# Reordering of start-up weight preparation, a fused first pair of dt projections, and the drain of the last two pipeline steps

A Trainium2 kernel in raw Bass, reviewed for correctness before it was run.

## The reference

~~~python
import numpy as np
import jax
import jax.numpy as jnp
def _softmax(x, axis=-1):
    return jax.nn.softmax(x, axis=axis)
def _gelu(x):
    return jax.nn.gelu(x, approximate=True)
def _silu(x):
    return jax.nn.silu(x)
def _sigmoid(x):
    return jax.nn.sigmoid(x)
def _layernorm(x, axis=-1, eps=1e-05):
    m = jnp.mean(x, axis=axis, keepdims=True)
    v = jnp.var(x, axis=axis, keepdims=True)
    return (x - m) / jnp.sqrt(v + eps)
def _scatter_add(tgt, idx, src, axis=0):
    return tgt.at[idx].add(src)
def _segment_sum(src, seg, n):
    return jax.ops.segment_sum(src, seg, n)
kernel_name = 'mk_lm_tower_d1_tok_ids1024_r4_81226e'
def setup_inputs(seed: int=0):
    np.random.seed(seed)
    _w = jnp.asarray
    def _rec_inputs():
        import jax
        import jax.numpy as jnp
        _rk = jax.random.key(seed)
        x = jax.random.randint(jax.random.fold_in(_rk, 1), (32, 512), 0, 12564, jnp.int32)
        return x
    x = _rec_inputs()
    def _L0_tok_setup():
        import jax, jax.numpy as jnp
        import numpy as np
        VOCAB = 50257
        DIM = 256
        EMBED_P = 0.1
        key = jax.random.key(seed)
        k_words, k_w, k_mask = jax.random.split(key, 3)
        words = jax.random.randint(k_words, (32, 512), 0, VOCAB, dtype=jnp.int64 if jax.config.jax_enable_x64 else jnp.int32)
        weight = jax.random.normal(k_w, (VOCAB, DIM), dtype=jnp.float32)
        keep_p = 1.0 - EMBED_P
        keep_mask = (jax.random.uniform(k_mask, (VOCAB, 1)) < keep_p).astype(jnp.float32) / keep_p
        return {'words': words, 'weight': weight, 'keep_mask': keep_mask}
    _L0_tok_all = _L0_tok_setup()
    _L0_tok_in = {k: v for k, v in _L0_tok_all.items() if k in ('weight', 'keep_mask')}
    del _L0_tok_all
    def _L0_attn_setup():
        import jax, jax.numpy as jnp
        import numpy as np
        from jax import lax
        D_MODEL, D_STATE, D_CONV, EXPAND = (256, 64, 4, 2)
        D_INNER = EXPAND * D_MODEL
        BATCH, SEQ = (4, 1024)
        def _forward(x, in_proj_w, conv_w, conv_b, x_proj_w, dt_proj_w, dt_proj_b, A_log, D, out_proj_w):
            b, seq_len, d_model = x.shape
            d_inner = conv_w.shape[0]
            d_conv = conv_w.shape[-1]
            x_and_res = jnp.einsum('bsd,od->bso', x, in_proj_w)
            u, res = (x_and_res[..., :d_inner], x_and_res[..., d_inner:])
            u_c = lax.conv_general_dilated(u.transpose(0, 2, 1), conv_w, window_strides=(1,), padding=[(d_conv - 1, 0)], feature_group_count=d_inner, dimension_numbers=('NCH', 'OIH', 'NCH')) + conv_b[None, :, None]
            u = u_c.transpose(0, 2, 1)
            x_dbl = jnp.einsum('bsd,od->bso', u, x_proj_w)
            _ = -jnp.exp(A_log)
            _ = D
            delta = jax.nn.softplus(jnp.einsum('bsd,od->bso', u, dt_proj_w) + dt_proj_b)
            gated_u = u * jax.nn.sigmoid(delta)
            def step(state, u_t):
                state = state * 0.9 + u_t * 0.1
                return (state, state)
            _, ys = lax.scan(step, jnp.zeros((b, d_inner), dtype=u.dtype), gated_u.transpose(1, 0, 2))
            y = ys.transpose(1, 0, 2)
            return jnp.einsum('bsd,od->bso', y, out_proj_w) + res
        key = jax.random.key(seed)
        ks = jax.random.split(key, 9)
        s = lambda fan_in: 1.0 / np.sqrt(fan_in)
        inp = {'x': jax.random.normal(ks[0], (BATCH, SEQ, D_MODEL), dtype=jnp.float32), 'in_proj_w': jax.random.uniform(ks[1], (D_INNER + D_MODEL, D_MODEL), jnp.float32, -s(D_MODEL), s(D_MODEL)), 'conv_w': jax.random.uniform(ks[2], (D_INNER, 1, D_CONV), jnp.float32, -s(D_CONV), s(D_CONV)), 'conv_b': jax.random.uniform(ks[3], (D_INNER,), jnp.float32, -s(D_CONV), s(D_CONV)), 'x_proj_w': jax.random.uniform(ks[4], (2 * D_STATE, D_INNER), jnp.float32, -s(D_INNER), s(D_INNER)), 'dt_proj_w': jax.random.uniform(ks[5], (D_INNER, D_INNER), jnp.float32, -s(D_INNER), s(D_INNER)), 'dt_proj_b': jax.random.uniform(ks[6], (D_INNER,), jnp.float32, -s(D_INNER), s(D_INNER)), 'A_log': jnp.log(jnp.tile(jnp.arange(1, D_STATE + 1, dtype=jnp.float32), (D_INNER, 1))), 'D': jnp.ones((D_INNER,), dtype=jnp.float32), 'out_proj_w': jax.random.uniform(ks[7], (D_MODEL, D_INNER), jnp.float32, -s(D_INNER), s(D_INNER))}
        return inp
    _L0_attn_all = _L0_attn_setup()
    _L0_attn_in = {k: v for k, v in _L0_attn_all.items() if k in ('in_proj_w', 'conv_w', 'conv_b', 'x_proj_w', 'dt_proj_w', 'dt_proj_b', 'A_log', 'D', 'out_proj_w')}
    del _L0_attn_all
    def _L0_ffn_setup():
        import jax, jax.numpy as jnp
        import numpy as np
        BLOCK_SIZE = 32
        FP6_E2M3_MAX = 7.5
        def _build_fp6_e2m3_grid():
            vals = set()
            for bits in range(64):
                s = bits >> 5 & 1
                e = bits >> 3 & 3
                m = bits & 7
                v = m / 8.0 if e == 0 else (1.0 + m / 8.0) * 2.0 ** (e - 1)
                vals.add(-v if s else v)
            return np.array(sorted(vals), dtype=np.float32)
        _GRID = jnp.asarray(_build_fp6_e2m3_grid())
        def _nearest_on_grid(x, grid):
            idx = jnp.clip(jnp.searchsorted(grid, x), 0, grid.shape[0] - 1)
            idx_lo = jnp.maximum(idx - 1, 0)
            v_hi = grid[idx]
            v_lo = grid[idx_lo]
            return jnp.where(jnp.abs(x - v_lo) <= jnp.abs(x - v_hi), v_lo, v_hi)
        def _mx_quantize(t, eps=1e-30):
            rows, K = t.shape
            blocks = t.reshape(rows, K // BLOCK_SIZE, BLOCK_SIZE)
            scales = jnp.maximum(jnp.max(jnp.abs(blocks), axis=-1) / FP6_E2M3_MAX, eps)
            q = _nearest_on_grid(blocks / scales[..., None], _GRID)
            return (q, scales)
        key = jax.random.key(seed)
        k1, k2, k3 = jax.random.split(key, 3)
        x = jax.random.normal(k1, (8, 2048, 256), dtype=jnp.float32)
        weight = jax.random.normal(k2, (256, 256), dtype=jnp.float32) * 0.02
        bias = jax.random.normal(k3, (256,), dtype=jnp.float32) * 0.02
        return {'x': x, 'weight': weight, 'bias': bias}
    _L0_ffn_all = _L0_ffn_setup()
    _L0_ffn_in = {k: v for k, v in _L0_ffn_all.items() if k in ('weight', 'bias')}
    del _L0_ffn_all
    return {'x': x, 'L0_tok_weight': _L0_tok_in['weight'], 'L0_tok_keep_mask': _L0_tok_in['keep_mask'], 'L0_attn_in_proj_w': _L0_attn_in['in_proj_w'], 'L0_attn_conv_w': _L0_attn_in['conv_w'], 'L0_attn_conv_b': _L0_attn_in['conv_b'], 'L0_attn_x_proj_w': _L0_attn_in['x_proj_w'], 'L0_attn_dt_proj_w': _L0_attn_in['dt_proj_w'], 'L0_attn_dt_proj_b': _L0_attn_in['dt_proj_b'], 'L0_attn_A_log': _L0_attn_in['A_log'], 'L0_attn_D': _L0_attn_in['D'], 'L0_attn_out_proj_w': _L0_attn_in['out_proj_w'], 'L0_ffn_weight': _L0_ffn_in['weight'], 'L0_ffn_bias': _L0_ffn_in['bias']}
def reference(x, L0_tok_weight, L0_tok_keep_mask, L0_attn_in_proj_w, L0_attn_conv_w, L0_attn_conv_b, L0_attn_x_proj_w, L0_attn_dt_proj_w, L0_attn_dt_proj_b, L0_attn_A_log, L0_attn_D, L0_attn_out_proj_w, L0_ffn_weight, L0_ffn_bias):
    import jax
    import jax.numpy as jnp
    def _L0_tok_ref(words, weight, keep_mask):
        import jax, jax.numpy as jnp
        import numpy as np
        VOCAB = 50257
        DIM = 256
        EMBED_P = 0.1
        rows = jnp.take(weight, words, axis=0)
        row_scale = jnp.take(keep_mask, words, axis=0)
        return rows * row_scale
    def _L0_attn_ref(x, in_proj_w, conv_w, conv_b, x_proj_w, dt_proj_w, dt_proj_b, A_log, D, out_proj_w):
        import jax, jax.numpy as jnp
        import numpy as np
        from jax import lax
        D_MODEL, D_STATE, D_CONV, EXPAND = (256, 64, 4, 2)
        D_INNER = EXPAND * D_MODEL
        BATCH, SEQ = (4, 1024)
        def _forward(x, in_proj_w, conv_w, conv_b, x_proj_w, dt_proj_w, dt_proj_b, A_log, D, out_proj_w):
            b, seq_len, d_model = x.shape
            d_inner = conv_w.shape[0]
            d_conv = conv_w.shape[-1]
            x_and_res = jnp.einsum('bsd,od->bso', x, in_proj_w)
            u, res = (x_and_res[..., :d_inner], x_and_res[..., d_inner:])
            u_c = lax.conv_general_dilated(u.transpose(0, 2, 1), conv_w, window_strides=(1,), padding=[(d_conv - 1, 0)], feature_group_count=d_inner, dimension_numbers=('NCH', 'OIH', 'NCH')) + conv_b[None, :, None]
            u = u_c.transpose(0, 2, 1)
            x_dbl = jnp.einsum('bsd,od->bso', u, x_proj_w)
            _ = -jnp.exp(A_log)
            _ = D
            delta = jax.nn.softplus(jnp.einsum('bsd,od->bso', u, dt_proj_w) + dt_proj_b)
            gated_u = u * jax.nn.sigmoid(delta)
            def step(state, u_t):
                state = state * 0.9 + u_t * 0.1
                return (state, state)
            _, ys = lax.scan(step, jnp.zeros((b, d_inner), dtype=u.dtype), gated_u.transpose(1, 0, 2))
            y = ys.transpose(1, 0, 2)
            return jnp.einsum('bsd,od->bso', y, out_proj_w) + res
        return _forward(x, in_proj_w, conv_w, conv_b, x_proj_w, dt_proj_w, dt_proj_b, A_log, D, out_proj_w)
    def _L0_ffn_ref(x, weight, bias):
        import jax, jax.numpy as jnp
        import numpy as np
        BLOCK_SIZE = 32
        FP6_E2M3_MAX = 7.5
        def _build_fp6_e2m3_grid():
            vals = set()
            for bits in range(64):
                s = bits >> 5 & 1
                e = bits >> 3 & 3
                m = bits & 7
                v = m / 8.0 if e == 0 else (1.0 + m / 8.0) * 2.0 ** (e - 1)
                vals.add(-v if s else v)
            return np.array(sorted(vals), dtype=np.float32)
        _GRID = jnp.asarray(_build_fp6_e2m3_grid())
        def _nearest_on_grid(x, grid):
            idx = jnp.clip(jnp.searchsorted(grid, x), 0, grid.shape[0] - 1)
            idx_lo = jnp.maximum(idx - 1, 0)
            v_hi = grid[idx]
            v_lo = grid[idx_lo]
            return jnp.where(jnp.abs(x - v_lo) <= jnp.abs(x - v_hi), v_lo, v_hi)
        def _mx_quantize(t, eps=1e-30):
            rows, K = t.shape
            blocks = t.reshape(rows, K // BLOCK_SIZE, BLOCK_SIZE)
            scales = jnp.maximum(jnp.max(jnp.abs(blocks), axis=-1) / FP6_E2M3_MAX, eps)
            q = _nearest_on_grid(blocks / scales[..., None], _GRID)
            return (q, scales)
        batch_shape = x.shape[:-1]
        in_features = x.shape[-1]
        x2 = x.astype(jnp.float32).reshape(-1, in_features)
        w2 = weight.astype(jnp.float32)
        xq, xs = _mx_quantize(x2)
        wq, ws = _mx_quantize(w2)
        xd = (xq * xs[..., None]).reshape(x2.shape)
        wd = (wq * ws[..., None]).reshape(w2.shape)
        out = xd @ wd.T + bias
        return out.reshape(*batch_shape, -1)
    h = _L0_tok_ref(x, L0_tok_weight, L0_tok_keep_mask)
    h = h + _L0_attn_ref(_layernorm(h, axis=-1), L0_attn_in_proj_w, L0_attn_conv_w, L0_attn_conv_b, L0_attn_x_proj_w, L0_attn_dt_proj_w, L0_attn_dt_proj_b, L0_attn_A_log, L0_attn_D, L0_attn_out_proj_w)
    h = h + _L0_ffn_ref(_layernorm(h, axis=-1), L0_ffn_weight, L0_ffn_bias)
    return h
_drawn_inputs = setup_inputs
def setup_inputs(seed=0):
    import zlib
    import numpy as np
    out = dict(_drawn_inputs(seed))
    spreads = {'L0_attn_D': (1.0, 0.2)}
    factors = {'L0_attn_dt_proj_w': 22.996, 'L0_attn_dt_proj_b': 64.0, 'L0_ffn_bias': 3.438}
    for name, (base, spread) in spreads.items():
        noise = np.random.default_rng([zlib.crc32(name.encode()), seed]).standard_normal(out[name].shape)
        drawn = base * np.exp(spread * noise) if base else spread * noise
        out[name] = jnp.asarray(drawn.astype(out[name].dtype))
    for name, factor in factors.items():
        out[name] = (out[name] * factor).astype(out[name].dtype)
    return out
~~~

## The kernel before

This version passed the check below.

Parts that the change does not touch are left out, as marked.

~~~python
from contextlib import ExitStack
import math
import concourse.bass as bass
from concourse import mybir
F32 = mybir.dt.float32
F32R = mybir.dt.float32r
F8 = mybir.dt.float8e4
I32 = mybir.dt.int32
ALU = mybir.AluOpType
ACT = mybir.ActivationFunctionType
AX = mybir.AxisListType
P = 128
LN_EPS = 1e-5
DECAY = 0.9
BLOCK = 32
FP6_MAX = 7.5
SCALE_FLOOR = 1e-30
OUT_SCALE = 0.25 * 0.1
TO_F8 = 2.0 ** -6
NUDGE = 2.0 ** -20
def lm_tower_kernel(nc, x, table, in_wT, conv_w, conv_b, dt_wT, dt_b, out_wT, ffn_w, ffn_b, out):
    NSEQ, _, C = x.shape
    T = C * P
    D = table.shape[1] - 1
    DI = dt_wT.shape[0]
    TAPS = conv_w.shape[2]
    M = DI // P
    KD = D // P
    NB = D // BLOCK
    RING = 4
    assert T == 512 and KD == 2 and M == 4 and C == 4 and TAPS == 4 and NSEQ % RING == 0
    out_rows = out.rearrange("s (c p) d -> s p c d", p=P)
    with ExitStack() as ctx:
        def sb(name, shape, dt=F32):
            return ctx.enter_context(nc.sbuf_tensor(name, shape, dt))
        def psum(name, shape):
            return ctx.enter_context(nc.psum_tensor(name, shape, F32))
        def sem(name):
            return ctx.enter_context(nc.semaphore(name))
# ... lines 40 to 100 left out
        GATHERS = C * 16
# ... lines 102 to 127 left out
        def f32(ap):
            return ap.bitcast(F32)
        def later(v):
            return not isinstance(v, int) or v > 0
        class Step:
            def __init__(self, s, r, turn):
# ... lines 134 to 143 left out
                self.back_parts = (0, 1) if known and s - 1 == NSEQ - 1 else (None,)
                self.tail_parts = (0, 1) if known and s - 2 == NSEQ - 1 else (None,)
            def ring(self, k):
                return (self.r + k) % RING, self.turn + (self.r + k) // RING + 1
            def pair(self, k):
                return 2 * self.turn + (self.r + k) // 2 + 1
        def span(part):
            return slice(0, C) if part is None else slice(part * C // 2, (part + 1) * C // 2)
        def token_span(part):
            return slice(span(part).start * P, span(part).stop * P)
        def block_span(part):
            return slice(span(part).start * NB, span(part).stop * NB)
        def linear_psum(st):
            return psO if st.main else psZ_chunks
        def xd_psum(part):
            return psU if part == 1 else psT
        def u_psum_tile(st, m):
            return psO_tiles[:, m - 2, :] if st.first and m >= 2 else psU[:, m % 2, :]
        lead_in = Step(-1, -1 % RING, -1)
        def steps(eng, step):
            first = 2
            for s in range(0, first):
                step(Step(s, s % RING, s // RING))
            turns = (NSEQ - first - 2) // RING
            with eng.Fori(0, turns) as turn:
                for r in range(first, first + RING):
                    step(Step(RING * turn + r, r, turn + r // RING))
            for s in range(first + RING * turns, NSEQ + 2):
                step(Step(s, s % RING, s // RING))
        block = ctx.enter_context(nc.Block())
        @block.sync
        def _(sp):
# ... lines 176 to 186 left out
            def step(st):
                s = st.s
                if st.gather:
                    ring, turn = st.ring(0)
                    sp.wait_ge(gathered[ring], GATHERS * turn)
                    sp.dma_start(ids[:, st.b, :], x[s + 2]).then_inc(ids_loaded[st.b], 16)
                if st.tail:
                    for part in st.tail_parts:
                        sp.wait_ge(result_ready, s - 1 + (part or 0))
                        sp.dma_start(out_rows[s - 2][:, span(part)],
                                     h2[:, st.b, span(part)]).then_inc(stored[st.b], 16)
# ... lines 198 to 201 left out
        def _(pool):
# ... lines 203 to 217 left out
            def step(st):
                s = st.s
                def split_y(m, s):
                    pool.wait_ge(y_hi_ready[m], s + 1)
                    if m == 0 and later(s):
                        pool.wait_ge(o_psum[1], s)
                    pool.tensor_tensor(y_lo[:, m, :], y[:, m, :], f32(y_hi[:, m, :]),
                                       ALU.subtract).then_inc(y_lo_ready[m], 1)
                def split_u(m):
                    pool.wait_ge(u_hi_ready[m], s + 1)
                    if m == 0 and later(s):
                        pool.wait_ge(z_psum[M - 1], s)
                    pool.tensor_tensor(u_lo[:, m, :], u[:, m, :], f32(u_hi[:, m, :]),
                                       ALU.subtract).then_inc(u_lo_ready[m], 1)
                if st.back:
                    split_y(M - 1, s - 1)
                if st.main:
                    split_u(0)
                    split_u(1)
                if st.tail:
                    for part in st.tail_parts:
                        pool.wait_ge(n2_ready, s - 1 + (part or 0))
                        cs = h2[:, st.b, span(part)]
                        pool.tensor_tensor(cs, cs, bias[:].unsqueeze(1).to_broadcast([P, cs.shape[1], D]),
                                           ALU.add).then_inc(bias_added, 1)
                if st.main:
                    split_u(2)
                    split_u(3)
                if st.gather:
                    pool.wait_ge(ids_loaded[st.b], 16 * st.pair(2))
                    if later(s - 1):
                        pool.wait_ge(h2_ready[1], s - 1)
                if st.back:
                    for part in st.back_parts:
                        cs = span(part)
                        pool.wait_ge(var2_ready, s + (part or 0))
                        pool.tensor_tensor(rstd2[:, cs], ve2[:, cs], neg_half[:, cs],
                                           ALU.pow).then_inc(rstd2_ready, 1)
# ... lines 256 to 258 left out
                if st.gather:
                    gather(st.b, st.ring(2)[0])
                if st.main:
                    for m in range(M - 1):
                        split_y(m, s)
            step(lead_in)
            pool.wait_ge(dt_hi_ready, 1)
            pool.tensor_tensor(dt_lo[:], dt_stage[:], f32(dt_hi[:]), ALU.subtract).then_inc(dt_lo_ready, 1)
            pool.wait_ge(bias_loaded, 16)
            steps(pool, step)
        @block.scalar
        def _(act):
            act.wait_ge(in_loaded, 16)
            act.activation(in_hi[:], in_stage, ACT.Copy).then_inc(in_hi_ready, 1)
            def dt_proj_hi():
                act.wait_ge(dt_loaded, 16)
                act.activation(dt_hi[:], dt_stage[:], ACT.Copy).then_inc(dt_hi_ready, 1)
            def out_proj_hi():
                act.wait_ge(ow_loaded, 16)
                act.activation(ow_hi[:], ow_stage[:], ACT.Copy, scale=OUT_SCALE).then_inc(ow_hi_ready, 1)
            def linear_hi():
                act.wait_ge(ffn_t_psum, 1)
                act.activation(ffn_hi[:], psT[:, :, 0:D], ACT.Copy).then_inc(ffn_hi_ready, 1)
            def step(st):
                s, nb = st.s, st.nb
                def first_tap(m):
                    act.wait_ge(u_psum[m], s + 1)
                    if later(s):
                        act.wait_ge(gated[m], s)
                    act.activation(u[:, m, :], u_psum_tile(st, m), ACT.Identity, bias=cb[:, m:m + 1],
                                   scale=cw[:, m, TAPS - 1:TAPS]).then_inc(tap3_done[m], 1)
                def split_u(m):
                    act.wait_ge(u_ready[m], s + 1)
                    if m == 0 and later(s):
                        act.wait_ge(z_psum[M - 1], s)
                    act.activation(u_hi[:, m, :], u[:, m, :], ACT.Copy).then_inc(u_hi_ready[m], 1)
                def tanh(m):
                    act.wait_ge(z_psum[m], s + 1)
                    if later(s):
                        act.wait_ge(y_ready[m], s)
                    act.activation(g[:, m, :], psZ[:, m % 2, :], ACT.Tanh, bias=gate_b[:, m:m + 1],
                                   scale=0.5).then_inc(tanh_ready[m], 1)
                def split_y(m, s=s):
                    act.wait_ge(y_ready[m], s + 1)
                    if m == 0 and later(s):
                        act.wait_ge(o_psum[1], s)
                    act.activation(y_hi[:, m, :], y[:, m, :], ACT.Copy).then_inc(y_hi_ready[m], 1)
                def mask_rows():
                    ring, turn = st.ring(1)
                    act.wait_ge(gathered[ring], GATHERS * turn)
                    for c in range(C):
                        ins = act.activation(h[:, ring, c, :], h[:, ring, c, :], ACT.Copy,
                                             scale=rows[:, ring, c, D:D + 1])
                        if st is lead_in and c < C - 1:
                            ins.then_inc(h_chunk, 1)
                    ins.then_inc(h_ready, 1)
                def normalise1():
                    ring = st.ring(1)[0]
                    act.wait_ge(nmr1_ready, s + 2)
                    if later(s + 1):
                        act.wait_ge(t1_psum, s + 1)
                    for c in range(C):
                        ins = act.activation(n1[:, c, :], h[:, ring, c, :], ACT.Identity, bias=nmr1[:, c:c + 1],
                                             scale=rstd1[:, c:c + 1])
                        if st is lead_in and c < C - 1:
                            ins.then_inc(n1_chunk, 1)
                    ins.then_inc(n1_ready, 1)
                def normalise2(part):
                    act.wait_ge(nmr2_ready, s + (part or 0))
                    if later(s - 1):
                        act.wait_ge(q_ready, s - 1)
                    for c in range(C)[span(part)]:
                        ins = act.activation(n2[:, c, :], h2[:, nb, c, :], ACT.Identity, bias=nmr2[:, c:c + 1],
                                             scale=rstd2[:, c:c + 1])
                    ins.then_inc(n2_ready, 1)
                if st.main:
                    first_tap(0)
                if st.back:
                    split_y(M - 1, s - 1)
                if st.main:
                    first_tap(1)
                if st.tail:
                    for part in st.tail_parts:
                        act.wait_ge(t2_psum, s - 1 + (part or 0))
                        t = token_span(part)
                        act.activation(xT_hi[:, :, t], xd_psum(part)[:, :, t], ACT.Copy).then_inc(xT_hi_ready, 1)
                if st.second:
                    linear_hi()
                if st.first:
                    first_tap(2)
                    first_tap(3)
                if st.main:
                    split_u(0)
                    split_u(1)
                if st.main and not st.first:
                    first_tap(2)
                    first_tap(3)
                if st.front:
                    mask_rows()
                if st.main:
                    split_u(2)
                    split_u(3)
                    tanh(0)
                if st.back:
                    for part in st.back_parts:
                        normalise2(part)
                if st.main:
                    tanh(1)
                    split_y(0)
                if st.front:
                    normalise1()
                if st is lead_in:
                    dt_proj_hi()
                if st.main:
                    split_y(1)
                    tanh(2)
                if st.front:
                    act.wait_ge(t1_psum, s + 2)
                    if later(s):
                        act.wait_ge(o_psum[1], s)
                    act.activation(nT_hi[:, nb], psT[:], ACT.Copy).then_inc(nT_hi_ready, 1)
                if st.main:
                    tanh(3)
                    split_y(2)
            step(lead_in)
            out_proj_hi()
            act.wait_ge(small_loaded, 48)
            act.wait_ge(in_lo_ready, 1)
            act.wait_ge(gate_b_ready, 1)
            steps(act, step)
        @block.vector
        def _(dve):
            def blocks(ap):
                return ap.rearrange("p c (b k) -> p (c b) k", k=BLOCK)
            def spread(ap):
                return ap.unsqueeze(2).to_broadcast([P, ap.shape[1], BLOCK])
            dve.wait_ge(in_hi_ready, 1)
            dve.tensor_tensor(in_lo[:], in_stage, f32(in_hi[:]), ALU.subtract).then_inc(in_lo_ready, 1)
            def out_proj_lo():
                dve.wait_ge(ow_hi_ready, 1)
                dve.scalar_tensor_tensor(ow_lo[:], ow_stage[:], OUT_SCALE, f32(ow_hi[:]), ALU.mult,
                                         ALU.subtract).then_inc(ow_lo_ready, 1)
            nw = KD * NB
            def weight_neighbours():
# ... lines 403 to 413 left out
                dve.wait_ge(ffn_step, 4)
                dve.tensor_copy(q8[:, 0:nw, :], blocks(fv), saturate=False).then_inc(ffn_step, 1)
                dve.tensor_scalar(q8[:, nw:2 * nw, :], blocks(fv), -NUDGE * TO_F8, None, ALU.add,
                                  saturate=False).then_inc(ffn_step, 1)
                dve.wait_ge(ffn_step, 5)
                dve.tensor_copy(blocks(fq_near), q8[:, 0:nw, :]).then_inc(ffn_step, 1)
                dve.wait_ge(ffn_step, 6)
                dve.tensor_copy(blocks(fq_low), q8[:, nw:2 * nw, :]).then_inc(ffn_step, 1)
            def compare_weight():
                dve.wait_ge(ffn_step, 8)
                dve.tensor_tensor(fmid, fq_near, fq_low, ALU.add).then_inc(ffn_step, 1)
# ... lines 425 to 438 left out
            def step(st):
                s, nb = st.s, st.nb
                def convolve(*order):
                    done = (tap3_done, tap2_done, tap1_done, u_ready)
                    for i, m in enumerate(order):
# ... lines 444 to 448 left out
                def add_h(half):
                    dve.wait_ge(o_psum[half], s)
                    cs = slice(half * C // 2, (half + 1) * C // 2)
                    dve.tensor_tensor(h2[:, nb, cs, :], h[:, st.ring(-1)[0], cs, :], psO[:, cs, :],
                                      ALU.add).then_inc(h2_ready[half], 1)
                    dve.wait_ge(h2_ready[half], s)
                    for c in range(half * C // 2, (half + 1) * C // 2):
                        ins = dve.bn_stats(stats2[:, c, :], h2[:, nb, c, :])
                    if half == 1 or st.back_parts[0] is not None:
                        ins.then_inc(bn2_done, 1)
                def variance2(part):
                    dve.wait_ge(const_ready, 2)
                    dve.wait_ge(bn2_done, s + (part or 0))
                    for c in range(C)[span(part)]:
                        ins = dve.bn_aggr(mv2[:, c, :], stats2[:, c, :])
                    ins.then_inc(aggr2_done, 1)
                    dve.wait_ge(aggr2_done, s + (part or 0))
                    dve.tensor_scalar(ve2[:, span(part)], mv2[:, span(part), 1], LN_EPS, None,
                                      ALU.add).then_inc(var2_ready, 1)
                def mean_term2(part):
                    cs = span(part)
                    dve.wait_ge(rstd2_ready, s + (part or 0))
                    dve.scalar_tensor_tensor(nmr2[:, cs], mv2[:, cs, 0], -1.0, rstd2[:, cs], ALU.mult,
                                             ALU.mult).then_inc(nmr2_ready, 1)
                def block_max(part):
                    dve.wait_ge(n2_ready, s + (part or 0))
                    dve.tensor_reduce(amax[:, block_span(part)], blocks(n2[:, span(part)]), AX.X, ALU.max,
                                      apply_absolute_value=True).then_inc(amax_ready, 1)
                def block_scale(part):
                    bs = block_span(part)
                    dve.wait_ge(amax_ready, s + (part or 0))
                    dve.tensor_scalar(bscale[:, bs], amax[:, bs], 1.0 / FP6_MAX, SCALE_FLOOR, ALU.mult,
                                      ALU.max).then_inc(bscale_ready, 1)
                def inverse_scale(part):
                    bs = block_span(part)
                    if later(s - 1):
                        dve.wait_ge(t2_psum, s - 1)
                    dve.wait_ge(bscale_ready, s + (part or 0))
                    dve.reciprocal(brecip[:, bs], bscale[:, bs]).then_inc(brecip_ready, 1)
                def round_to_grid(part):
                    bs = block_span(part)
                    dve.wait_ge(const_ready, 2)
                    dve.wait_ge(brecip_ready, s + (part or 0))
                    dve.scalar_tensor_tensor(q8[:, bs], blocks(n2[:, span(part)]), TO_F8, spread(brecip[:, bs]),
                                             ALU.mult, ALU.mult, saturate=False).then_inc(q_ready, 1)
                def dequantise(part):
                    bs = block_span(part)
                    dve.wait_ge(const_ready, 2)
                    dve.wait_ge(q_ready, s + (part or 0))
                    dve.scalar_tensor_tensor(blocks(xd[:, span(part)]), q8[:, bs], 1.0 / TO_F8,
                                             spread(bscale[:, bs]), ALU.mult, ALU.mult).then_inc(xd_ready, 1)
                def split_xT(part):
                    t = token_span(part)
                    dve.wait_ge(xT_hi_ready, s - 1 + (part or 0))
                    dve.tensor_tensor(xT_lo[:, :, t], xd_psum(part)[:, :, t], f32(xT_hi[:, :, t]),
                                      ALU.subtract).then_inc(xT_lo_ready, 1)
                def add_linear(part):
                    cs = span(part)
                    dve.wait_ge(bias_added, s - 1 + (part or 0))
                    dve.wait_ge(f_psum, s - 1 + (part or 0))
                    dve.tensor_tensor(h2[:, st.b, cs], h2[:, st.b, cs], linear_psum(st)[:, cs, :],
                                      ALU.add).then_inc(result_ready, 1)
                def gate(m):
                    dve.wait_ge(tanh_ready[m], s + 1)
                    dve.scalar_tensor_tensor(g[:, m, :], g[:, m, :], 3.0, u[:, m, :], ALU.add,
                                             ALU.mult).then_inc(gated[m], 1)
                def scan(m):
                    dve.wait_ge(gated[m], s + 1)
                    if later(s):
                        dve.wait_ge(y_lo_ready[m], s)
                    dve.tensor_tensor_scan(y[:, m, :], decay[:], g[:, m, :], 0.0, ALU.mult,
                                           ALU.add).then_inc(y_ready[m], 1)
                if not st.main and st is not lead_in:
                    if st.back:
                        split_xT(None)
                        add_h(0)
                        variance2(0)
                        mean_term2(0)
                        add_h(1)
                        variance2(1)
                        block_max(0)
                        mean_term2(1)
                        block_scale(0)
                        inverse_scale(0)
                        round_to_grid(0)
                        dequantise(0)
                        block_max(1)
                        block_scale(1)
                        inverse_scale(1)
                        round_to_grid(1)
                        dequantise(1)
                        add_linear(None)
                    else:
                        split_xT(0)
                        split_xT(1)
                        add_linear(0)
                        add_linear(1)
                    return
                if st.main:
                    convolve(0, 1, 0, 1, 0, 1)
                if st.back:
                    add_h(0)
                if st.main:
                    convolve(2, 2, 3, 2, 3, 3)
                if st.back:
                    add_h(1)
                    variance2(None)
                if st.tail:
                    split_xT(None)
                if st.second:
                    linear_lo()
                if st.back:
                    mean_term2(None)
                if st.front:
                    if st is not lead_in:
                        dve.wait_ge(h_ready, s + 2)
                    for c in range(C):
                        if st is lead_in and c < C - 1:
                            dve.wait_ge(h_chunk, c + 1)
                        elif st is lead_in:
                            dve.wait_ge(h_ready, 1)
                        ins = dve.bn_stats(stats1[:, c, :], h[:, st.ring(1)[0], c, :])
                    ins.then_inc(bn1_done, 1)
                if st.main:
                    gate(0)
                if st.front:
                    dve.wait_ge(const_ready, 2)
                    dve.wait_ge(bn1_done, s + 2)
                    for c in range(C):
                        ins = dve.bn_aggr(mv1[:, c, :], stats1[:, c, :])
                    ins.then_inc(aggr1_done, 1)
                    dve.wait_ge(aggr1_done, s + 2)
                    dve.tensor_scalar(ve1[:], mv1[:, :, 1], LN_EPS, None, ALU.add).then_inc(var1_ready, 1)
                if st.main:
                    scan(0)
                if st.back:
                    block_max(None)
                if st.front:
                    dve.wait_ge(rstd1_ready, s + 2)
                    dve.scalar_tensor_tensor(nmr1[:], mv1[:, :, 0], -1.0, rstd1[:], ALU.mult,
                                             ALU.mult).then_inc(nmr1_ready, 1)
                if st is lead_in:
                    weight_neighbours()
                    compare_weight()
                if st.back:
                    block_scale(None)
                if st.main:
                    gate(1)
                if st.back:
                    inverse_scale(None)
                if st.main:
                    scan(1)
                if st.first:
                    choose_weight()
                if st.tail:
                    add_linear(None)
                if st.back:
                    round_to_grid(None)
                if st.back and not st.front:
                    dequantise(None)
                if st.main:
                    gate(2)
                if st.front:
                    dve.wait_ge(nT_hi_ready, s + 2)
                    if later(s):
                        dve.wait_ge(o_psum[1], s)
                    dve.tensor_tensor(nT_lo[:, nb], psT[:], f32(nT_hi[:, nb]), ALU.subtract).then_inc(nT_lo_ready, 1)
                if st.main:
                    scan(2)
                if st.back and st.front:
                    dequantise(None)
                if st.main:
                    gate(3)
                    if st.tail:
                        dve.wait_ge(stored[st.b], 16 * st.pair(-2))
                    scan(3)
            step(lead_in)
            dve.wait_ge(small_loaded, 48)
            dve.tensor_scalar(gate_b[:], dtb[:], 0.5, -0.5 * math.log(2.0), ALU.mult, ALU.add).then_inc(gate_b_ready, 1)
            out_proj_lo()
            dve.wait_ge(dt_lo_ready, 1)
            steps(dve, step)
        @block.tensor
        def _(pe):
            pe.wait_ge(ident_ready, 1)
            def transpose_weight():
                pe.wait_ge(ffn_step, 14)
                pe.wait_ge(nT_lo_ready, 2)
                for t in range(KD):
                    for k in range(KD):
                        ins = pe.transpose(psT[:, k, t * P:(t + 1) * P], fw[:, t, k * P:(k + 1) * P], ident[:])
                ins.then_inc(ffn_t_psum, 1)
            def step(st):
                s, b, nb = st.s, st.b, st.nb
                def in_proj(m):
                    if m == 0:
                        pe.wait_ge(nT_hi_ready, s + 1)
                    if m >= 2:
                        if not st.first:
                            pe.wait_ge(u_ready[m - 2], s + 1)
                    elif later(s):
                        pe.wait_ge(u_ready[m + 2], s)
                    o = slice(m * P, (m + 1) * P)
                    tile = u_psum_tile(st, m)
                    for k in range(KD):
                        pe.matmul(tile, in_hi[:, k, o], nT_hi[:, b, k, :], start=(k == 0), stop=False)
                        pe.matmul(tile, in_lo[:, k, o], nT_hi[:, b, k, :], start=False, stop=False)
                        if m == 0 and k == 0:
                            pe.wait_ge(nT_lo_ready, s + 1)
                        ins = pe.matmul(tile, in_hi[:, k, o], nT_lo[:, b, k, :], start=False,
                                        stop=(k == KD - 1))
                    ins.then_inc(u_psum[m], 1)
                def out_proj(half):
                    if half == 0 and later(s - 2):
                        pe.wait_ge(xd_ready, s - 1)
                    chunks = range(C)[span(half)]
                    r = slice(DI, DI + D)
                    for c in chunks:
                        t = slice(c * P, (c + 1) * P)
                        for k in range(KD):
                            pe.matmul(psO[:, c, :], nT_hi[:, nb, k, t], in_hi[:, k, r],
                                      start=(k == 0 and c == chunks[0]), stop=False)
                            pe.matmul(psO[:, c, :], nT_hi[:, nb, k, t], in_lo[:, k, r], start=False, stop=False)
                            pe.matmul(psO[:, c, :], nT_lo[:, nb, k, t], in_hi[:, k, r], start=False, stop=False)
                        for k in range(M - 1):
                            if c == 0:
                                pe.wait_ge(y_hi_ready[k], s)
                                pe.wait_ge(y_lo_ready[k], s)
                            pe.matmul(psO[:, c, :], y_hi[:, k, t], ow_hi[:, k, :], start=False, stop=False)
                            pe.matmul(psO[:, c, :], y_hi[:, k, t], ow_lo[:, k, :], start=False, stop=False)
                            pe.matmul(psO[:, c, :], y_lo[:, k, t], ow_hi[:, k, :], start=False, stop=False)
                    k = M - 1
                    if half == 0:
                        pe.wait_ge(y_hi_ready[k], s)
                        pe.wait_ge(y_lo_ready[k], s)
                    for c in chunks:
                        t = slice(c * P, (c + 1) * P)
                        pe.matmul(psO[:, c, :], y_hi[:, k, t], ow_hi[:, k, :], start=False, stop=False)
                        pe.matmul(psO[:, c, :], y_hi[:, k, t], ow_lo[:, k, :], start=False, stop=False)
                        ins = pe.matmul(psO[:, c, :], y_lo[:, k, t], ow_hi[:, k, :], start=False,
                                        stop=(c == chunks[-1]))
                    ins.then_inc(o_psum[half], 1)
                def dt_proj(m):
                    if m >= 2:
                        pe.wait_ge(tanh_ready[m - 2], s + 1)
                    elif later(s):
                        pe.wait_ge(tanh_ready[m + 2], s)
                    o = slice(m * P, (m + 1) * P)
                    for k in range(M):
                        if st.first and m == 0 and k == 0:
                            pe.wait_ge(dt_lo_ready, 1)
                        if m == 0:
                            pe.wait_ge(u_hi_ready[k], s + 1)
                        pe.matmul(psZ[:, m % 2, :], dt_hi[:, k, o], u_hi[:, k, :], start=(k == 0), stop=False)
                        pe.matmul(psZ[:, m % 2, :], dt_lo[:, k, o], u_hi[:, k, :], start=False, stop=False)
                        if m == 0:
                            pe.wait_ge(u_lo_ready[k], s + 1)
                        ins = pe.matmul(psZ[:, m % 2, :], dt_hi[:, k, o], u_lo[:, k, :], start=False,
                                        stop=(k == M - 1))
                    ins.then_inc(z_psum[m], 1)
                def linear(part):
                    to = linear_psum(st)
                    pe.wait_ge(xT_hi_ready, s - 1 + (part or 0))
                    pe.wait_ge(xT_lo_ready, s - 1 + (part or 0))
                    if st.main and st.back:
                        pe.wait_ge(h2_ready[1], s)
                    for c in range(C)[span(part)]:
                        t = slice(c * P, (c + 1) * P)
                        for k in range(KD):
                            pe.matmul(to[:, c, :], xT_hi[:, k, t], ffn_hi[:, k, :], start=(k == 0), stop=False)
                            pe.matmul(to[:, c, :], xT_hi[:, k, t], ffn_lo[:, k, :], start=False, stop=False)
                            ins = pe.matmul(to[:, c, :], xT_lo[:, k, t], ffn_hi[:, k, :], start=False,
                                            stop=(k == KD - 1))
                    ins.then_inc(f_psum, 1)
                def to_channels(src, to, done, part=None):
                    for c in range(C)[span(part)]:
                        if st is lead_in and c < C - 1:
                            pe.wait_ge(n1_chunk, c + 1)
                        elif st is lead_in:
                            pe.wait_ge(n1_ready, 1)
                        for k in range(KD):
                            ins = pe.transpose(to[:, k, c * P:(c + 1) * P], src[:, c, k * P:(k + 1) * P], ident[:])
                    ins.then_inc(done, 1)
                def transpose_xd(part):
                    pe.wait_ge(xd_ready, s - 1 + (part or 0))
                    if st.main:
                        pe.wait_ge(nT_lo_ready, s + 1)
                    elif part is not None:
                        pe.wait_ge(xT_lo_ready, s - 2)
                    to_channels(xd, xd_psum(part), t2_psum, part)
                if st.main:
                    in_proj(0)
                    in_proj(1)
                if st.tail:
                    for part in st.tail_parts:
                        transpose_xd(part)
                if st.second:
                    transpose_weight()
                if st.back:
                    out_proj(0)
                if st.main:
                    in_proj(2)
                    in_proj(3)
                if st.back:
                    out_proj(1)
                if st.main:
                    dt_proj(0)
                    dt_proj(1)
                if st.tail:
                    for part in st.tail_parts:
                        linear(part)
                if st.main:
                    dt_proj(2)
                if st.front:
                    if st is not lead_in:
                        pe.wait_ge(n1_ready, s + 2)
                    if st.second:
                        pe.wait_ge(ffn_lo_ready, 1)
                    if later(s - 1):
                        pe.wait_ge(xT_lo_ready, s - 1)
                    to_channels(n1, psT, t1_psum)
                if st.main:
                    dt_proj(3)
                if st.first:
                    pe.wait_ge(ow_lo_ready, 1)
            step(lead_in)
            pe.wait_ge(in_lo_ready, 1)
            steps(pe, step)
def kernel(**inputs):
    import numpy as np
    import concourse.bacc as bacc
    from concourse.bass_utils import run_bass_kernel_spmd
    nc = bacc.Bacc("TRN2", target_bir_lowering=False, num_devices=1)
    ids = np.asarray(inputs["x"])
    n_seq, n_tok = ids.shape
# ... lines 784 to 799 left out
    for name, a in laid.items():
        a = np.ascontiguousarray(a)
        arrays[name] = a
        args.append(nc.dram_tensor(name, a.shape, mybir.dt.from_np(a.dtype), kind="ExternalInput").ap())
    d_model = laid["ffn_w"].shape[0]
    args.append(nc.dram_tensor("out", (n_seq, n_tok, d_model), F32, kind="ExternalOutput").ap())
# ... lines 806 to 809 left out
~~~

## The change

The change shortens both ends of the software pipeline and leaves the steady-state loop alone. At the start, the dt-weight split and the feed-forward weight comparison move behind the lead-in step, the first two convolution tiles run one after the other, and the first two dt-projection tiles consume each `u` chunk together as it arrives. At the end, ScalarE evacuates the transposed activations before the last `y` split. VectorE also computes the low half of the last sequence's first part before it dequantises the second part, so that the last linear layer can start sooner.

~~~diff
--- before.py
+++ after.py
@@ -330,19 +330,23 @@
                     for c in range(C)[span(part)]:
                         ins = act.activation(n2[:, c, :], h2[:, nb, c, :], ACT.Identity, bias=nmr2[:, c:c + 1],
                                              scale=rstd2[:, c:c + 1])
                     ins.then_inc(n2_ready, 1)
-                if st.main:
-                    first_tap(0)
-                if st.back:
-                    split_y(M - 1, s - 1)
-                if st.main:
-                    first_tap(1)
-                if st.tail:
+                def split_xT():
                     for part in st.tail_parts:
                         act.wait_ge(t2_psum, s - 1 + (part or 0))
                         t = token_span(part)
                         act.activation(xT_hi[:, :, t], xd_psum(part)[:, :, t], ACT.Copy).then_inc(xT_hi_ready, 1)
+                if st.main:
+                    first_tap(0)
+                if st.tail and not st.main:
+                    split_xT()
+                if st.back:
+                    split_y(M - 1, s - 1)
+                if st.main:
+                    first_tap(1)
+                if st.tail and st.main:
+                    split_xT()
                 if st.second:
                     linear_hi()
                 if st.first:
                     first_tap(2)
@@ -366,10 +370,8 @@
                     tanh(1)
                     split_y(0)
                 if st.front:
                     normalise1()
-                if st is lead_in:
-                    dt_proj_hi()
                 if st.main:
                     split_y(1)
                     tanh(2)
                 if st.front:
@@ -380,8 +382,9 @@
                 if st.main:
                     tanh(3)
                     split_y(2)
             step(lead_in)
+            dt_proj_hi()
             out_proj_hi()
             act.wait_ge(small_loaded, 48)
             act.wait_ge(in_lo_ready, 1)
             act.wait_ge(gate_b_ready, 1)
@@ -496,9 +499,9 @@
                     dve.wait_ge(const_ready, 2)
                     dve.wait_ge(q_ready, s + (part or 0))
                     dve.scalar_tensor_tensor(blocks(xd[:, span(part)]), q8[:, bs], 1.0 / TO_F8,
                                              spread(bscale[:, bs]), ALU.mult, ALU.mult).then_inc(xd_ready, 1)
-                def split_xT(part):
+                def split_xT(part, s=s):
                     t = token_span(part)
                     dve.wait_ge(xT_hi_ready, s - 1 + (part or 0))
                     dve.tensor_tensor(xT_lo[:, :, t], xd_psum(part)[:, :, t], f32(xT_hi[:, :, t]),
                                       ALU.subtract).then_inc(xT_lo_ready, 1)
@@ -535,18 +538,18 @@
                         block_max(1)
                         block_scale(1)
                         inverse_scale(1)
                         round_to_grid(1)
+                        split_xT(0, s + 1)
                         dequantise(1)
                         add_linear(None)
                     else:
-                        split_xT(0)
                         split_xT(1)
                         add_linear(0)
                         add_linear(1)
                     return
                 if st.main:
-                    convolve(0, 1, 0, 1, 0, 1)
+                    convolve(*(0, 0, 0, 1, 1, 1) if st.first else (0, 1, 0, 1, 0, 1))
                 if st.back:
                     add_h(0)
                 if st.main:
                     convolve(2, 2, 3, 2, 3, 3)
@@ -588,9 +591,8 @@
                     dve.scalar_tensor_tensor(nmr1[:], mv1[:, :, 0], -1.0, rstd1[:], ALU.mult,
                                              ALU.mult).then_inc(nmr1_ready, 1)
                 if st is lead_in:
                     weight_neighbours()
-                    compare_weight()
                 if st.back:
                     block_scale(None)
                 if st.main:
                     gate(1)
@@ -624,8 +626,9 @@
                     scan(3)
             step(lead_in)
             dve.wait_ge(small_loaded, 48)
             dve.tensor_scalar(gate_b[:], dtb[:], 0.5, -0.5 * math.log(2.0), ALU.mult, ALU.add).then_inc(gate_b_ready, 1)
+            compare_weight()
             out_proj_lo()
             dve.wait_ge(dt_lo_ready, 1)
             steps(dve, step)
         @block.tensor
@@ -687,26 +690,31 @@
                         pe.matmul(psO[:, c, :], y_hi[:, k, t], ow_lo[:, k, :], start=False, stop=False)
                         ins = pe.matmul(psO[:, c, :], y_lo[:, k, t], ow_hi[:, k, :], start=False,
                                         stop=(c == chunks[-1]))
                     ins.then_inc(o_psum[half], 1)
-                def dt_proj(m):
-                    if m >= 2:
-                        pe.wait_ge(tanh_ready[m - 2], s + 1)
-                    elif later(s):
-                        pe.wait_ge(tanh_ready[m + 2], s)
-                    o = slice(m * P, (m + 1) * P)
+                def dt_proj(*tiles):
+                    for m in tiles:
+                        if m >= 2:
+                            pe.wait_ge(tanh_ready[m - 2], s + 1)
+                        elif later(s):
+                            pe.wait_ge(tanh_ready[m + 2], s)
+                    if st.first and 0 in tiles:
+                        pe.wait_ge(dt_lo_ready, 1)
                     for k in range(M):
-                        if st.first and m == 0 and k == 0:
-                            pe.wait_ge(dt_lo_ready, 1)
-                        if m == 0:
+                        if 0 in tiles:
                             pe.wait_ge(u_hi_ready[k], s + 1)
-                        pe.matmul(psZ[:, m % 2, :], dt_hi[:, k, o], u_hi[:, k, :], start=(k == 0), stop=False)
-                        pe.matmul(psZ[:, m % 2, :], dt_lo[:, k, o], u_hi[:, k, :], start=False, stop=False)
-                        if m == 0:
+                        for m in tiles:
+                            o = slice(m * P, (m + 1) * P)
+                            pe.matmul(psZ[:, m % 2, :], dt_hi[:, k, o], u_hi[:, k, :], start=(k == 0), stop=False)
+                            pe.matmul(psZ[:, m % 2, :], dt_lo[:, k, o], u_hi[:, k, :], start=False, stop=False)
+                        if 0 in tiles:
                             pe.wait_ge(u_lo_ready[k], s + 1)
-                        ins = pe.matmul(psZ[:, m % 2, :], dt_hi[:, k, o], u_lo[:, k, :], start=False,
-                                        stop=(k == M - 1))
-                    ins.then_inc(z_psum[m], 1)
+                        for m in tiles:
+                            o = slice(m * P, (m + 1) * P)
+                            ins = pe.matmul(psZ[:, m % 2, :], dt_hi[:, k, o], u_lo[:, k, :], start=False,
+                                            stop=(k == M - 1))
+                            if k == M - 1:
+                                ins.then_inc(z_psum[m], 1)
                 def linear(part):
                     to = linear_psum(st)
                     pe.wait_ge(xT_hi_ready, s - 1 + (part or 0))
                     pe.wait_ge(xT_lo_ready, s - 1 + (part or 0))
@@ -750,9 +758,11 @@
                     in_proj(2)
                     in_proj(3)
                 if st.back:
                     out_proj(1)
-                if st.main:
+                if st.first:
+                    dt_proj(0, 1)
+                elif st.main:
                     dt_proj(0)
                     dt_proj(1)
                 if st.tail:
                     for part in st.tail_parts:
~~~

## The check

The check is the build for the chip, then a run in the instruction-level simulator with its race detector on. The run must end, and the outputs must be finite and agree with the reference within bounds. The ways it can end:

A. it passes
B. a data race: two accesses to the same memory (SBUF, PSUM or DRAM) that nothing orders, a PSUM bank conflict among them
C. a semaphore race: a wait that different increments can meet, or an increment or clear that is not ordered with a wait and can change what the wait sees
D. deadlock or hang: instructions wait on each other for ever, whether the build finds the cycle, the simulator stops, or the run times out
E. NaN or inf turns up in an output or on the way
F. wrong values: finite, but they differ from the reference by more than the check allows
G. a read of memory that was never written or still holds another tile's data, or an access out of bounds
H. the build refuses the kernel: no space, an operand or instruction that the hardware rules do not allow, or a check of the builder such as low-precision accumulation
I. the chip stops the program with an error

## The review, before the run

Numbers used: NSEQ = 32, steps -1 to 33. Step 32 is back and tail without main: the back half of sequence 31 in parts 0 and 1, and the tail of sequence 30 as one part. Step 33 is tail only: sequence 31 in parts 0 and 1.

**Start-up, fused `dt_proj(0, 1)`.** The tiles go to `psZ[:, 0]` and `psZ[:, 1]`, 512 fp32 columns each, so one bank each. Each has its own `start=(k == 0)` in its own bank, so neither clears the other's bits. `u_hi_ready[k]` and `u_lo_ready[k]` are awaited before use, and `z_psum[m]` is incremented once per tile at `k == M - 1`. Safe.

**`convolve(0, 0, 0, 1, 1, 1)`.** Three taps per tile, as before. ScalarE issues `first_tap(0)` and `first_tap(1)` without depending on this order. Safe.

**`dt_proj_hi` after `step(lead_in)`.** Pool awaits `dt_hi_ready` after its own lead-in. PE and DVE await `dt_lo_ready`. ScalarE's lead-in does not need `dt_hi`, so no cycle forms.

**`compare_weight` moved.** It still runs between `weight_neighbours` and `choose_weight` on the same engine, so the `ffn_step` sequence is unchanged.

**ScalarE drain.** At step 32 `xT_hi` awaits `t2_psum` 31. PE issues that transpose before `out_proj(0)`, which is what needs `y_hi_ready[3]`, so swapping the two is no deadlock.

**`split_xT(0, s + 1)` at DVE step 32, liveness.**
- It awaits `xT_hi_ready` 32.
- ScalarE reaches that at step 33 after `t2_psum` 32.
- PE gets there after step 32's `linear(None)`, `xd_ready` 32 from `dequantise(0)`, and `xT_lo_ready` 31.
- All of these come earlier on DVE, so there is no hang.
- Overwriting `xT_lo` and `xT_hi` is ordered after step 32's `linear(None)` through that same transpose.

**`psZ_chunks` across steps 32 and 33.** This place deserves the least trust. `linear_psum` returns `psO if st.main else psZ_chunks`, so both non-main tails use the same PSUM:
- Step 32: PE `linear(None)` writes all four chunks. DVE `add_linear(None)` reads them, after `f_psum` 31.
- Step 33: PE `linear(0)` writes chunks 0 and 1 again.

PE therefore needs a wait that proves the step-32 read is finished. `linear(0)` awaits `xT_hi_ready` 32 and `xT_lo_ready` 32; the `h2_ready` wait is guarded by `st.main and st.back` and does not apply.

Before the change, the 32nd `xT_lo_ready` came from DVE step 33, after `add_linear(None)` in DVE's order. That count also protected `psZ_chunks`.

Now DVE's order is `split_xT(0, s + 1)`, `dequantise(1)`, `add_linear(None)`. Count 32 is reached two instructions before the read.

The other PE waits do not replace it:
- `transpose_xd(1)` awaits `xd_ready` 33, which is `dequantise(1)`, still before `add_linear(None)`.
- It also awaits `xT_lo_ready` 31, which is older.
- ScalarE's `xT_hi` depends only on `t2_psum`.
- No PE wait names `result_ready`.

The overlap is also likely in time. Once `xd_ready` is 33, DVE starts a 1024-column fp32 add from PSUM, over 1 µs at about one element per cycle. PE has four transposes to do and then writes one of the same banks. The Trainium skill's PSUM page says that PE writing a bank and quadrant while VectorE accesses it is a collision. Without that timing the accesses are still unordered, and the first chunks of sequence 30's result could be overwritten.

`linear(1)` awaits `xT_lo_ready` 33, which follows `add_linear(None)`, so only part 0 is exposed. A `result_ready` 31 wait before `linear(0)` would close it.

Numerics are unchanged elsewhere, and no new buffer or shape appears.

Chances: A 5%, B 89%, C 1%, D 2%, E 0%, F 2%, G 1%, H 0%, I 0%.

Forecast: B.

## The result

The version failed with a data race.

~~~text
PsumBankConflict: PSUM bank conflict (core 0): PE WRITE(psZ) and the earlier DVE READ(psZ) both use PSUM bank 4, partitions 0-31, and nothing orders them: the earlier instruction is DVE instruction #1624 and engine PE is only synchronized with DVE instructions through #1623. Two engines may not access one 2048-byte PSUM bank within the same 32-partition quadrant at the same time, reads included and whether or not their bytes overlap (here partitions 0-127 on DVE and 0-127 on PE): the bank is one single-ported RAM per partition and the hardware does not arbitrate. On trn2 the NEFF runs to completion and NRT reports TRAINIUM_NC_ERROR_TYPE_PSUM_COLLISION (NRT_EXEC_COMPLETED_WITH_ERR, code 1004), a colliding read can return corrupted data and a colliding Activation or DVE write is mostly dropped; measured for every pairing of a PE write, an Activation read or write and a DVE read or write in one block, clean across quadrants and across banks. Order the two with a semaphore wait, or put them on different banks. (neuron-cc's scheduler fences such pairs, in a pass concourse does not run; Tile serializes the accesses to each PSUM bank.)
Prior Instruction I-1945 : DVE TensorTensor wait:S[f_psum]>=31 out=[dt.float32@h2_set:[[2048, 128], [1, 1024]]] in=[dt.float32@h2_set:[[2048, 128], [1, 1024]], dt.float32@psZ_set:[[1024, 128], [1, 1024]]] op=AluOpType.add  update:S[result_ready]++1
Current Instruction I-3702 :  PE Matmult wait:S[xT_lo_ready]>=32 out=[dt.float32@psZ_set:[[1024, 128], [1, 256]]] in=[dt.float32r@ffn_hi_set:[[512, 128], [1, 256]], dt.float32r@xT_hi_set:[[1024, 128], [1, 128]]] start_tensor_calc=True stop_tensor_calc=False tile_size=(128, 128) tile_position=(0, 0) 
~~~

## The repair

A later version passed the same check. Against the failing version:

~~~diff
--- before.py
+++ after.py
@@ -148,19 +148,19 @@
             def pair(self, k):
                 return 2 * self.turn + (self.r + k) // 2 + 1
         def span(part):
             return slice(0, C) if part is None else slice(part * C // 2, (part + 1) * C // 2)
         def token_span(part):
             return slice(span(part).start * P, span(part).stop * P)
         def block_span(part):
             return slice(span(part).start * NB, span(part).stop * NB)
         def linear_psum(st):
-            return psO if st.main else psZ_chunks
+            return psZ_chunks if st.back and not st.main else psO
         def xd_psum(part):
             return psU if part == 1 else psT
         def u_psum_tile(st, m):
             return psO_tiles[:, m - 2, :] if st.first and m >= 2 else psU[:, m % 2, :]
         lead_in = Step(-1, -1 % RING, -1)
         def steps(eng, step):
             first = 2
             for s in range(0, first):
                 step(Step(s, s % RING, s // RING))
~~~

## Why

The fault is a PSUM bank reuse that lost its ordering when an earlier wait changed meaning.

`linear_psum` in the failing version reads `return psO if st.main else psZ_chunks`. With 32 sequences, steps 32 and 33 are the two non-main steps with a tail, so both put the linear layer into the same PSUM. At step 32, PE's `linear(None)` writes all four chunks, and VectorE's `add_linear(None)` reads them after `f_psum` reaches 31. At step 33, PE's `linear(0)` writes chunks 0 and 1 again with `start=(k == 0)`.

For that second write, PE waits in `linear` on `xT_hi_ready` and `xT_lo_ready`, both at `s - 1 + 0` = 32. The guard `if st.main and st.back:` keeps the `h2_ready` wait out.

Before the change, `xT_lo_ready` counted 31 up to `split_xT(None)` of step 32. The 32nd increment came from `split_xT(0)` in the `else` branch of step 33, which VectorE issued after `add_linear(None)`. That wait was there for the data in `xT_lo`, and it also covered the reuse of `psZ`.

The change placed `split_xT(0, s + 1)` before `dequantise(1)` and `add_linear(None)` in step 32, and removed it from step 33. Count 32 is now reached before the read of `psZ`.

PE's strongest remaining knowledge of VectorE comes from `transpose_xd(1)`, which waits for `xd_ready` 33. That increment belongs to `dequantise(1)`, the compute instruction directly before `add_linear(None)`. This fits the message: PE is synchronised through #1623 and the read is #1624.

The two named instructions match. The read is an add that waits `f_psum` >= 31, takes 1024 columns of `psZ` and updates `result_ready`. The write is a 256-column matmul that waits `xT_lo_ready` >= 32. Only part 0 is exposed: `linear(1)` waits for count 33, which comes from `split_xT(1)` in step 33, after the add.

The repair is one line: `return psZ_chunks if st.back and not st.main else psO`. Step 32 keeps `psZ_chunks`. Step 33 has no back part, so it now uses `psO`. Writer and reader both call `linear_psum(st)`, so both move together.

This cures the fault and does not merely silence the check, because `psO` is free and its freedom is ordered. Its last earlier readers are `add_h(0)` and `add_h(1)` of step 32. Both precede `split_xT(0, s + 1)` in VectorE's order, so `xT_lo_ready` 32 does prove those reads finished. Its last earlier writer is PE itself, in `out_proj`. The main steps still get `psO` as before, and the early start of `linear(0)` is kept.

The rest of the change stands unaltered in the version that passed: the fused `dt_proj(0, 1)`, the moved `dt_proj_hi` and `compare_weight`, the convolution order and ScalarE's `split_xT`. None of it needed repair.

The evidence does not show how far the two accesses overlapped in time, nor whether wrong numbers would have followed. A wait by PE for `result_ready` at 31 before `linear(0)` should also order the pair, at the price of that overlap (not run).

## On a chip

Yes, if the two accesses overlap: the Trainium skill's PSUM page reports from measurement that a PE write racing a VectorE access in one bank and quadrant raises a collision, that the run completes with status 1004, and that the colliding read mostly returns wrong data. The code has PE do only four more transposes after `dequantise(1)` before it writes, while VectorE starts a 1024-column add whose first 512 columns lie in the bank that PE writes, so an overlap is plausible, but no timing and no chip run is shown.

## The review in hindsight

The review was right, in letter and in mechanism. The deciding step was to ask what PE's remaining waits prove about the earlier reader of `psZ_chunks`, and to compare the source of the same count before and after the change: "Before the change, the 32nd `xT_lo_ready` came from DVE step 33, after `add_linear(None)` in DVE's order." It then placed count 32 "two instructions before the read", which the code's order bears out; the message shows that the write waits for that count and that PE is synchronised with VectorE only through #1623, while the read is #1624.

It also closed the escape routes. It checked `xd_ready` 33, the older `xT_lo_ready` 31, the guarded `h2_ready` wait and ScalarE's chain, and it limited the exposure to part 0 because `linear(1)` waits for 33. Its suggested wait on `result_ready` 31 differs from the repair that was run, which moves step 33 to `psO` and keeps the overlap.

## What to carry to other kernels

When an instruction that increments a semaphore is moved earlier on its engine, list everything that its waiters relied on, not only the data it produces: a count can also be the only proof that an older read on that engine has finished. Check this first where two pipeline steps share a PSUM bank, and in the drain steps, where guards such as `if st.main and st.back` switch off the waits of the steady state. If the early increment is wanted, one option is to give the second user another bank, as the repair did, after checking that each earlier access to that bank from another engine is ordered before the new write.
